# First version of a full pre-norm block (causal linear attention and a top-2 mixture of eight experts) with hand-placed semaphores on all five engines

A Trainium2 kernel in raw Bass, reviewed for correctness before it was run.

## The reference

~~~python
import numpy as np
import jax
import jax.numpy as jnp
def _softmax(x, axis=-1):
    return jax.nn.softmax(x, axis=axis)
def _gelu(x):
    return jax.nn.gelu(x, approximate=True)
def _silu(x):
    return jax.nn.silu(x)
def _sigmoid(x):
    return jax.nn.sigmoid(x)
def _layernorm(x, axis=-1, eps=1e-05):
    m = jnp.mean(x, axis=axis, keepdims=True)
    v = jnp.var(x, axis=axis, keepdims=True)
    return (x - m) / jnp.sqrt(v + eps)
def _scatter_add(tgt, idx, src, axis=0):
    return tgt.at[idx].add(src)
def _segment_sum(src, seg, n):
    return jax.ops.segment_sum(src, seg, n)
kernel_name = 'mk_seq_preln_d1_jaxref_r8_93ebb0'
def setup_inputs(seed: int=0):
    np.random.seed(seed)
    _w = jnp.asarray
    def _L0_attn_setup():
        import jax, jax.numpy as jnp
        import numpy as np
        from jax import lax
        N_EMBD = 128
        N_HEAD = 16
        HEAD_DIM = N_EMBD // N_HEAD
        EPS = 1e-06
        B, T = (4, 256)
        def _feature_map(x):
            return jax.nn.elu(x) + 1.0
        key = jax.random.key(seed)
        ks = jax.random.split(key, 5)
        scale = 1.0 / np.sqrt(N_EMBD)
        return {'x': jax.random.normal(ks[0], (B, T, N_EMBD), jnp.float32), 'W_attn': jax.random.normal(ks[1], (N_EMBD, 3 * N_EMBD), jnp.float32) * scale, 'b_attn': jax.random.normal(ks[2], (3 * N_EMBD,), jnp.float32) * 0.01, 'W_proj': jax.random.normal(ks[3], (N_EMBD, N_EMBD), jnp.float32) * scale, 'b_proj': jax.random.normal(ks[4], (N_EMBD,), jnp.float32) * 0.01}
    _L0_attn_in = _L0_attn_setup()
    def _L0_ffn_setup():
        import jax, jax.numpy as jnp
        import numpy as np
        B, S, D = (4, 256, 128)
        EXP = 4
        H = EXP * D
        E = 8
        TOP_K = 2
        key = jax.random.key(seed)
        ks = jax.random.split(key, 8)
        scale1 = 1.0 / np.sqrt(D)
        scale2 = 1.0 / np.sqrt(H)
        x = jax.random.normal(ks[0], (B, S, D), dtype=jnp.float32)
        W1 = jax.random.uniform(ks[1], (E, D, H), jnp.float32, -scale1, scale1)
        b1 = jax.random.uniform(ks[2], (E, H), jnp.float32, -scale1, scale1)
        W2 = jax.random.uniform(ks[3], (E, H, D), jnp.float32, -scale2, scale2)
        b2 = jax.random.uniform(ks[4], (E, D), jnp.float32, -scale2, scale2)
        Wr = jax.random.uniform(ks[5], (D, E), jnp.float32, -scale1, scale1)
        br = jax.random.uniform(ks[6], (E,), jnp.float32, -scale1, scale1)
        return {'input_emb': x, 'W1': W1, 'b1': b1, 'W2': W2, 'b2': b2, 'Wr': Wr, 'br': br}
    _L0_ffn_in = _L0_ffn_setup()
    _d = {'L0_attn_x': _L0_attn_in['x'], 'L0_attn_W_attn': _L0_attn_in['W_attn'], 'L0_attn_b_attn': _L0_attn_in['b_attn'], 'L0_attn_W_proj': _L0_attn_in['W_proj'], 'L0_attn_b_proj': _L0_attn_in['b_proj'], 'L0_ffn_W1': _L0_ffn_in['W1'], 'L0_ffn_b1': _L0_ffn_in['b1'], 'L0_ffn_W2': _L0_ffn_in['W2'], 'L0_ffn_b2': _L0_ffn_in['b2'], 'L0_ffn_Wr': _L0_ffn_in['Wr'], 'L0_ffn_br': _L0_ffn_in['br']}
    _x0 = _d['L0_attn_x']
    _d['L0_attn_x'] = jax.random.normal(jax.random.fold_in(jax.random.key(seed), 1), (16, 256, 128), dtype=_x0.dtype)
    del _x0
    return _d
def reference(L0_attn_x, L0_attn_W_attn, L0_attn_b_attn, L0_attn_W_proj, L0_attn_b_proj, L0_ffn_W1, L0_ffn_b1, L0_ffn_W2, L0_ffn_b2, L0_ffn_Wr, L0_ffn_br):
    def _L0_attn_ref(x, W_attn, b_attn, W_proj, b_proj):
        import jax, jax.numpy as jnp
        import numpy as np
        from jax import lax
        N_EMBD = 128
        N_HEAD = 16
        HEAD_DIM = N_EMBD // N_HEAD
        EPS = 1e-06
        B, T = (4, 256)
        def _feature_map(x):
            return jax.nn.elu(x) + 1.0
        Bb, Tt, C = x.shape
        qkv = x @ W_attn + b_attn
        q, k, v = jnp.split(qkv, 3, axis=-1)
        def to_heads(t):
            return t.reshape(Bb, Tt, N_HEAD, HEAD_DIM).transpose(1, 0, 2, 3)
        q = _feature_map(to_heads(q))
        k = _feature_map(to_heads(k))
        v = to_heads(v)
        def step(carry, inp):
            kv, ksum = carry
            qt, kt, vt = inp
            kv = kv + kt[..., :, None] * vt[..., None, :]
            ksum = ksum + kt
            num = jnp.einsum('bhi,bhij->bhj', qt, kv)
            den = jnp.einsum('bhi,bhi->bh', qt, ksum)[..., None] + EPS
            return ((kv, ksum), num / den)
        init = (jnp.zeros((Bb, N_HEAD, HEAD_DIM, HEAD_DIM), x.dtype), jnp.zeros((Bb, N_HEAD, HEAD_DIM), x.dtype))
        _, y = lax.scan(step, init, (q, k, v))
        y = y.transpose(1, 0, 2, 3).reshape(Bb, Tt, C)
        return y @ W_proj + b_proj
    def _L0_ffn_ref(input_emb, W1, b1, W2, b2, Wr, br):
        import jax, jax.numpy as jnp
        import numpy as np
        B, S, D = (4, 256, 128)
        EXP = 4
        H = EXP * D
        E = 8
        TOP_K = 2
        logits = jnp.einsum('bsd,de->bse', input_emb, Wr) + br
        route_w = jax.nn.softmax(logits, axis=-1)
        _, topk_idx = jax.lax.top_k(route_w, TOP_K)
        mask = jax.nn.one_hot(topk_idx, E, dtype=route_w.dtype).sum(-2)
        routed = route_w * mask
        routed = routed / routed.sum(axis=-1, keepdims=True)
        h = jax.nn.relu(jnp.einsum('bsd,edh->ebsh', input_emb, W1) + b1[:, None, None, :])
        expert_out = jnp.einsum('ebsh,ehd->ebsd', h, W2) + b2[:, None, None, :]
        return jnp.einsum('bse,ebsd->bsd', routed, expert_out)
    x = L0_attn_x
    x = x + _L0_attn_ref(_layernorm(x, axis=-1), L0_attn_W_attn, L0_attn_b_attn, L0_attn_W_proj, L0_attn_b_proj)
    x = x + _L0_ffn_ref(_layernorm(x, axis=-1), L0_ffn_W1, L0_ffn_b1, L0_ffn_W2, L0_ffn_b2, L0_ffn_Wr, L0_ffn_br)
    return x
_drawn_inputs = setup_inputs
def setup_inputs(seed=0):
    import zlib
    import numpy as np
    out = dict(_drawn_inputs(seed))
    spreads = {}
    factors = {'L0_attn_b_attn': 3.594, 'L0_attn_b_proj': 3.761, 'L0_ffn_b1': 3.826, 'L0_ffn_b2': 3.225}
    for name, (base, spread) in spreads.items():
        noise = np.random.default_rng([zlib.crc32(name.encode()), seed]).standard_normal(out[name].shape)
        drawn = base * np.exp(spread * noise) if base else spread * noise
        out[name] = jnp.asarray(drawn.astype(out[name].dtype))
    for name, factor in factors.items():
        out[name] = (out[name] * factor).astype(out[name].dtype)
    return out
~~~

## The kernel

A first version; none has passed the check yet.

The kernel runs the whole block in one launch with x resident in SBUF. It does layernorm, the QKV projection, causal linear attention by triangular prefix matmuls, the output projection with residual, a second layernorm, routing, and all eight experts weighted by the routing gates. Work is software-pipelined over 16 sequences with two-deep buffers, and several semaphores are pre-credited so that the first trips pass. Expert weights and activations are scaled by powers of two and split into fp16 high and low parts for near-fp32 accuracy, and the weight-maximum reduction is placed amid the attention work on GpSimd.

~~~python
from contextlib import ExitStack
import concourse.bass as bass
from concourse import mybir
F32 = mybir.dt.float32
F16 = mybir.dt.float16
BF16 = mybir.dt.bfloat16
I32 = mybir.dt.int32
ALU = mybir.AluOpType
ACT = mybir.ActivationFunctionType
AX = mybir.AxisListType
def block_kernel(nc, x_d, wqkv_d, bqkv_d, wproj_d, bproj_d, w1_d, b1_d, w2_d, b2_d, wr_d, br_d, out_d):
    P = 128
    SEQS, T, D = x_d.shape
    NT = SEQS * T // P
    U = SEQS
    TPU = T // P
    H, DH = 16, D // 16
    E, _, HID = w1_d.shape
    HC = HID // P
    DV = DH + 1
    KV = DV * DH
    LN_EPS, DEN_EPS = 1e-5, 1e-6
    LOADS = 4
    TPL = NT // LOADS
    assert TPU == 2 and D == P and U % 2 == 0
    HEADS = [(0, 6), (6, 11), (11, 16)]
    X_SCALE = 2.0 ** 11
    W_TOP = 2.0 ** 9
    H_TOP = 2.0 ** 14
    TOK = 512
    NB = NT * P // TOK
    SUB = TOK // P
    xv = x_d.rearrange("s (a p) d -> p (s a) d", p=P)
    ov = out_d.rearrange("s (a p) d -> p (s a) d", p=P)
    with ExitStack() as ctx:
        def sb(name, shape, dt=F32):
            return ctx.enter_context(nc.sbuf_tensor(name, shape, dt))
        def sem(name):
            return ctx.enter_context(nc.semaphore(name))
        ps = ctx.enter_context(nc.psum_tensor("ps", [P, 8, 512], F32))
        x = sb("x", [P, NT, D])
        wqkv = sb("wqkv", [P, 3 * D])
        bqkv = sb("bqkv", [P, 3 * D])
        wproj = sb("wproj", [P, D])
        bproj = sb("bproj", [P, D])
        wr = sb("wr", [P, E])
        br = sb("br", [P, E])
        w1h = sb("w1h", [P, E, HID], F16)
        w1l = sb("w1l", [P, E, HID], F16)
        w2h = sb("w2h", [P, E, HC, D], F16)
        w2l = sb("w2l", [P, E, HC, D], F16)
        wf = sb("wf", [P, 2, E * HID])
        b1r = sb("b1r", [E * HC, P])
        b1T = sb("b1T", [P, E * HC])
        b1s = sb("b1s", [P, E * HC])
        b2p = sb("b2p", [3, E, D], BF16)
        ones3 = sb("ones3", [3, P], BF16)
        ident = sb("ident", [P, P])
        tri = sb("tri", [P, P])
        ones = sb("ones", [P, P])
        neghalf = sb("neghalf", [P, NT])
        iota_i = sb("iota_i", [P, E], I32)
        iota = sb("iota", [P, E])
        st = sb("st", [P, NT, 6])
        lnt = sb("lnt", [P, 6, NT])
        rstd = sb("rstd", [P, 2, NT])
        xn_s = sb("xn_s", [P, 2, TPU, D])
        xT_s = sb("xT_s", [P, 2, T])
        work = sb("work", [P, 2 * H * KV])
        qk = sb("qk", [P, NT, 2 * D])
        vaug = sb("vaug", [P, NT, H, DV])
        kv_s = sb("kv_s", [P, 2, TPU, H, KV])
        nd = sb("nd", [P, NT, H * DV])
        rd = sb("rd", [P, NT, H])
        lg = sb("lg", [P, NT, E])
        r8 = sb("r8", [P, 5, NT, E])
        r1 = sb("r1", [P, 8, NT])
        routed = sb("routed", [P, NT, E])
        b2hml = sb("b2hml", [1, 3, E * D], BF16)
        sc = sb("sc", [P, 24])
        ndf = nd[:, :, :].rearrange("p t n -> p (t n)")
        xTh = ndf[:, 0:NT * P // 2].bitcast(F16)
        xTl = ndf[:, NT * P // 2:NT * P].bitcast(F16)
        b2r = ndf[0:1, 0:E * D]
        b2s = ndf[0:1, E * D:2 * E * D]
        b2f = ndf[0:1, 2 * E * D:3 * E * D]
        te = work[:, 0:4 * T * 2].rearrange("p (w a t d) -> p w a t d", w=2, a=2, t=TPU)
        t_s, e_s = te[:, 0], te[:, 1]
        m_s = work[:, :].rearrange("p (a n) -> p a n", a=2)
        h32 = qk[:, 0:16, :].rearrange("p (b c n) d -> p b c (n d)", b=2, c=HC)
        hh = vaug[:, 0:15, :, :].rearrange("p t h d -> p (t h d)")[:, 0:2048].bitcast(F16).rearrange(
            "p (b c n) -> p b c n", b=2, c=HC)
        hl = vaug[:, 15:31, :, :].rearrange("p t h d -> p (t h d)")[:, 0:2048].bitcast(F16).rearrange(
            "p (b c n) -> p b c n", b=2, c=HC)
        x_in = [sem(f"x_in{g}") for g in range(LOADS)]
        wq_in = sem("wq_in")
        w1_in = sem("w1_in")
        w2_in = sem("w2_in")
        small_in = [sem(f"small_in{g}") for g in range(7)]
        const_done = sem("const_done")
        chain = sem("chain")
        pchain = sem("pchain")
        achain = sem("achain")
        stats_done = sem("stats_done")
        rstd_done = sem("rstd_done")
        bn_done = sem("bn_done")
        norm_done = sem("norm_done")
        xT_done = sem("xT_done")
        xT_out = sem("xT_out")
        qkv_done = sem("qkv_done")
        qkv_free = sem("qkv_free")
        t_done = sem("t_done")
        relu_done = sem("relu_done")
        exp_done = sem("exp_done")
        phi_done = sem("phi_done")
        kv_done = sem("kv_done")
        pfx_done = sem("pfx_done")
        m_done = sem("m_done")
        red_done = sem("red_done")
        xb_done = sem("xb_done")
        y_done = sem("y_done")
        yT_done = sem("yT_done")
        yT_out = sem("yT_out")
        proj_done = sem("proj_done")
        x2_done = sem("x2_done")
        var2_done = sem("var2_done")
        norm2_done = sem("norm2_done")
        x2T_done = sem("x2T_done")
        x2T_out = sem("x2T_out")
        xh_done = sem("xh_done")
        xl_done = sem("xl_done")
        lg_done = sem("lg_done")
        lgs_done = sem("lgs_done")
        gap_done = sem("gap_done")
        gexp_done = sem("gexp_done")
        routed_done = sem("routed_done")
        b1T_done = sem("b1T_done")
        b1T_out = sem("b1T_out")
        wabs_done = sem("wabs_done")
        wmax_done = sem("wmax_done")
        wall_done = sem("wall_done")
        scale_done = sem("scale_done")
        whi_done = sem("whi_done")
        wlo_done = sem("wlo_done")
        b2_done = sem("b2_done")
        b2_in = sem("b2_in")
        up_done = sem("up_done")
        relu1_done = sem("relu1_done")
        hi_done = sem("hi_done")
        lo_done = sem("lo_done")
        down_done = sem("down_done")
        acc_done = sem("acc_done")
        out_done = sem("out_done")
        block = ctx.enter_context(nc.Block())
        def units(eng, body, first, end):
            with eng.Fori(first // 2, end // 2) as it:
                for par in range(2):
                    body(it * 2 + par, par)
        def tiles(t, u):
            return t[:, bass.ds(u * TPU, TPU)]
        @block.sync
        def _(sp):
            for g in range(LOADS):
                sp.dma_start(x[:, g * TPL:(g + 1) * TPL, :], xv[:, g * TPL:(g + 1) * TPL, :]).then_inc(x_in[g], 16)
            sp.dma_start(wf[:, 0, :].rearrange("p (e h) -> p e h", e=E), w1_d.rearrange("e d h -> d e h")).then_inc(w1_in, 16)
            sp.dma_start(wf[:, 1, :].rearrange("p (e c d) -> p e c d", e=E, c=HC),
                         w2_d.rearrange("e (c p) d -> p e c d", p=P)).then_inc(w2_in, 16)
            sp.wait_ge(b2_done, 1)
            for r in range(3):
                sp.dma_start(b2p[r:r + 1, :, :].rearrange("p e d -> p (e d)"), b2hml[0:1, r, :]).then_inc(b2_in, 16)
            for b in range(NB):
                sp.wait_ge(acc_done, (b + 1) * E * SUB + 2 * SUB)
                sp.dma_start(ov[:, b * SUB:(b + 1) * SUB, :], x[:, b * SUB:(b + 1) * SUB, :]).then_inc(out_done, 16)
            sp.wait_ge(out_done, 16 * NB)
        @block.gpsimd
        def _(pool):
            nc.gpsimd.memset(ident[:], 0.0).then_inc(pchain, 1)
            nc.gpsimd.memset(ones[:], 1.0).then_inc(pchain, 1)
            nc.gpsimd.memset(ones3[:], 1.0).then_inc(const_done, 1)
            nc.gpsimd.memset(neghalf[:], -0.5).then_inc(const_done, 1)
            nc.gpsimd.memset(vaug[:, :, :, DH:DV], 1.0).then_inc(const_done, 1)
            nc.gpsimd.iota(iota_i[:], [[1, E]], base=0, channel_multiplier=0).then_inc(pchain, 1)
            pool.wait_ge(pchain, 3)
            nc.gpsimd.affine_select(out=ident[:], in_=ident[:], compare_op=ALU.not_equal, fill=1.0, base=0,
                                    pattern=[[-1, P]], channel_multiplier=1).then_inc(const_done, 1)
            nc.gpsimd.affine_select(out=tri[:], in_=ones[:], compare_op=ALU.is_ge, fill=0.0, base=0,
                                    pattern=[[1, P]], channel_multiplier=-1).then_inc(const_done, 1)
            nc.gpsimd.tensor_copy(iota[:], iota_i[:]).then_inc(const_done, 1)
            pool.wait_ge(const_done, 6)
            pool.wait_ge(stats_done, 1)
            nc.gpsimd.tensor_tensor(rstd[:, 0, :], lnt[:, 4, :], neghalf[:], ALU.pow).then_inc(rstd_done, 1)
            def kv_products(u, par):
                pool.wait_ge(phi_done, u + 1)
                pool.wait_ge(pfx_done, u * 2 + 2)
                for a in range(TPU):
                    k = qk[:, bass.ds(u * TPU + a, 1), D:2 * D].rearrange("p a (h i) -> p (a h) i", i=DH)
                    v = vaug[:, bass.ds(u * TPU + a, 1), :, :].rearrange("p a h j -> p (a h) j")
                    nc.gpsimd.tensor_tensor(kv_s[:, par, a].rearrange("p h (j i) -> p h j i", j=DV),
                                            k.unsqueeze(2).broadcast_to([P, H, DV, DH]),
                                            v.unsqueeze(3).broadcast_to([P, H, DV, DH]), ALU.mult).then_inc(kv_done, 1)
            units(pool, kv_products, 0, U // 2)
            pool.wait_ge(wmax_done, 3)
            nc.gpsimd.partition_all_reduce(sc[:, 4:7], sc[:, 0:3], P, bass.bass_isa.ReduceOp.max).then_inc(wall_done, 1)
            units(pool, kv_products, U // 2, U)
            pool.wait_ge(small_in[1], 16)
            for g in range(LOADS):
                xg = x[:, g * TPL:(g + 1) * TPL, :]
                nc.gpsimd.tensor_tensor(xg, xg, bproj[:, :].unsqueeze(1).broadcast_to([P, TPL, D]), ALU.add).then_inc(xb_done, 1)
            pool.wait_ge(var2_done, 1)
            nc.gpsimd.tensor_tensor(rstd[:, 1, :], lnt[:, 4, :], neghalf[:], ALU.pow).then_inc(rstd_done, 1)
        @block.scalar
        def _(act):
            act.dma_start(wqkv[:, :], wqkv_d).then_inc(wq_in, 16)
            act.dma_start(bqkv[:, :], bqkv_d.partition_broadcast(P)).then_inc(small_in[0], 16)
            act.dma_start(bproj[:, :], bproj_d.partition_broadcast(P)).then_inc(small_in[1], 16)
            act.dma_start(wproj[:, :], wproj_d).then_inc(small_in[2], 16)
            act.dma_start(wr[:, :], wr_d).then_inc(small_in[3], 16)
            act.dma_start(br[:, :], br_d.partition_broadcast(P)).then_inc(small_in[4], 16)
            act.dma_start(b1r[:, :], b1_d.rearrange("e (c p) -> (e c) p", p=P)).then_inc(small_in[5], 16)
            act.dma_start(b2r, b2_d.rearrange("e d -> (e d)").unsqueeze(0)).then_inc(small_in[6], 16)
            act.wait_ge(b1T_done, 1)
            nc.scalar.activation(b1T[:, :], ps[:, 6, 0:E * HC], ACT.Copy).then_inc(b1T_out, 1)
            act.wait_ge(b1T_out, 1)
            def copy_xT(u, par):
                act.wait_ge(xT_done, u + 1)
                nc.scalar.activation(xT_s[:, par, :], ps[:, par, 0:T], ACT.Copy).then_inc(xT_out, 1)
            copy_xT(0, 0)
            copy_xT(1, 1)
            def features(it, last):
                for par in range(2):
                    u = it * 2 + par
                    act.wait_ge(t_done, u + 1)
                    nc.scalar.activation(e_s[:, par], t_s[:, par], ACT.Relu, scale=-1.0).then_inc(relu_done, 1)
                    act.wait_ge(relu_done, u + 1)
                    nc.scalar.activation(e_s[:, par], e_s[:, par], ACT.Exp, scale=-1.0).then_inc(exp_done, 1)
                if not last:
                    for par in range(2):
                        copy_xT(it * 2 + par + 2, par)
            with act.Fori(0, U // 2 - 1) as it:
                features(it, False)
            features(U // 2 - 1, True)
            act.wait_ge(w1_in, 16)
            nc.scalar.activation(w1h[:].rearrange("p e h -> p (e h)").bitcast(BF16), wf[:, 0], ACT.Abs).then_inc(wabs_done, 1)
            act.wait_ge(w2_in, 16)
            nc.scalar.activation(w2h[:].rearrange("p e c d -> p (e c d)").bitcast(BF16), wf[:, 1], ACT.Abs).then_inc(wabs_done, 1)
            nc.scalar.activation(b1s[:], b1T[:], ACT.Abs).then_inc(wabs_done, 1)
            act.wait_ge(scale_done, 1)
            nc.scalar.activation(w1h[:].rearrange("p e h -> p (e h)"), wf[:, 0], ACT.Copy, scale=sc[:, 12:13]).then_inc(whi_done, 1)
            nc.scalar.activation(w2h[:].rearrange("p e c d -> p (e c d)"), wf[:, 1], ACT.Copy, scale=sc[:, 13:14]).then_inc(whi_done, 1)
            nc.scalar.activation(b1s[:], b1T[:], ACT.Copy, scale=sc[:, 17:18]).then_inc(achain, 1)
            def copy_yT(u, par):
                act.wait_ge(yT_done, u + 1)
                act.wait_ge(proj_done, u + 1)
                nc.scalar.activation(xT_s[:, par, :], ps[:, par, 0:T], ACT.Copy).then_inc(yT_out, 1)
            units(act, copy_yT, 0, U)
            def copy_x2T(u, par):
                act.wait_ge(x2T_done, u + 1)
                act.wait_ge(lg_done, u + 1)
                act.wait_ge(xl_done, u + 1)
                nc.scalar.activation(xT_s[:, par, :], ps[:, 4 + par, 0:T], ACT.Copy).then_inc(x2T_out, 1)
                nc.scalar.activation(xTh[:, bass.ds(u * T, T)], ps[:, 4 + par, 0:T], ACT.Copy, scale=X_SCALE).then_inc(xh_done, 1)
            units(act, copy_x2T, 0, U)
            act.wait_ge(gap_done, 1)
            nc.scalar.activation(r1[:, 4, :], r1[:, 3, :], ACT.Exp).then_inc(gexp_done, 1)
            act.wait_ge(achain, 1)
            def hidden(b, e):
                for c in range(HC):
                    n = b * (E * HC) + (e * HC + c)
                    act.wait_ge(up_done, n + 1)
                    act.wait_ge(lo_done, n + 1)
                    nc.scalar.activation(h32[:, e % 2, c], ps[:, c, :], ACT.Relu, bias=b1s[:, e * HC + c:e * HC + c + 1],
                                         scale=sc[:, 18:19]).then_inc(relu1_done, 1)
                    act.wait_ge(relu1_done, n + HC + 1)
                    act.wait_ge(down_done, b * E + (e + 1))
                    nc.scalar.activation(hh[:, e % 2, c], h32[:, e % 2, c], ACT.Copy).then_inc(hi_done, 1)
            with act.Fori(0, NB) as b:
                for e in range(E):
                    hidden(b, e)
        @block.vector
        def _(dve):
            count = {"chain": 0}
            def link(ins):
                count["chain"] += 1
                ins.then_inc(chain, 1)
                dve.wait_ge(chain, count["chain"])
            for s, n in ((qkv_free, 4), (pfx_done, 2), (m_done, 2), (red_done, 2), (proj_done, 2), (lg_done, 2),
                         (xl_done, 2), (x2_done, 2), (lgs_done, 2), (relu1_done, HC), (lo_done, 2 * HC), (down_done, 2),
                         (acc_done, 2 * SUB)):
                dve.sem_inc(s, n)
            for g in range(LOADS):
                dve.wait_ge(x_in[g], 16)
                with dve.Fori(0, TPL // 4) as i:
                    for j in range(4):
                        t = i * 4 + (j + g * TPL)
                        nc.vector.bn_stats(st[:, bass.ds(t, 1), :].rearrange("p a s -> p (a s)"),
                                           x[:, bass.ds(t, 1), :].rearrange("p a d -> p (a d)")).then_inc(bn_done, 1)
            dve.wait_ge(bn_done, NT)
            def moments():
                me, qe, mo, qo = (st[:, :, c] for c in (1, 2, 4, 5))
                nc.vector.tensor_tensor(lnt[:, 0, :], me, mo, ALU.add)
                link(nc.vector.tensor_tensor(lnt[:, 1, :], me, mo, ALU.subtract))
                nc.vector.tensor_tensor(lnt[:, 2, :], qe, qo, ALU.add)
                link(nc.vector.scalar_tensor_tensor(out=lnt[:, 5, :], in0=lnt[:, 1, :], scalar=0.25, in1=lnt[:, 1, :],
                                                    op0=ALU.mult, op1=ALU.mult))
                nc.vector.tensor_scalar(lnt[:, 3, :], lnt[:, 0, :], 0.5, None, ALU.mult)
                link(nc.vector.scalar_tensor_tensor(out=lnt[:, 0, :], in0=lnt[:, 2, :], scalar=1.0 / D, in1=lnt[:, 5, :],
                                                    op0=ALU.mult, op1=ALU.add))
                return nc.vector.tensor_scalar(lnt[:, 4, :], lnt[:, 0, :], LN_EPS, None, ALU.add)
            moments().then_inc(stats_done, 1)
            dve.wait_ge(stats_done, 1)
            dve.wait_ge(rstd_done, 1)
            def norm(u, par, which, done):
                for a in range(TPU):
                    t = u * TPU + a
                    ins = nc.vector.tensor_scalar(xn_s[:, par, a], x[:, bass.ds(t, 1), :].rearrange("p a d -> p (a d)"),
                                                  lnt[:, 3, bass.ds(t, 1)], rstd[:, which, bass.ds(t, 1)],
                                                  ALU.subtract, ALU.mult)
                ins.then_inc(done, 1)
            norm(0, 0, 0, norm_done)
            norm(1, 1, 0, norm_done)
            dve.wait_ge(small_in[0], 16)
            dve.wait_ge(const_done, 6)
            def project_in(it, last):
                for par in range(2):
                    u = it * 2 + par
                    pq = ps[:, 2 + 2 * par:4 + 2 * par, :]
                    dve.wait_ge(qkv_done, u + 1)
                    nc.vector.tensor_tensor(t_s[:, par], pq[:, :, 0:2 * D],
                                            bqkv[:, 0:2 * D].unsqueeze(1).broadcast_to([P, TPU, 2 * D]),
                                            ALU.add).then_inc(t_done, 1)
                    nc.vector.tensor_tensor(tiles(vaug, u)[:, :, :, 0:DH],
                                            pq[:, :, 2 * D:3 * D].rearrange("p a (h j) -> p a h j", j=DH),
                                            bqkv[:, 2 * D:3 * D].rearrange("p (h j) -> p h j", j=DH).unsqueeze(1)
                                            .broadcast_to([P, TPU, H, DH]), ALU.add).then_inc(qkv_free, 2)
                if not last:
                    for par in range(2):
                        norm(it * 2 + par + 2, par, 0, norm_done)
                for par in range(2):
                    u = it * 2 + par
                    dve.wait_ge(exp_done, u + 1)
                    nc.vector.scalar_tensor_tensor(out=tiles(qk, u), in0=t_s[:, par], scalar=0.0, in1=e_s[:, par],
                                                   op0=ALU.max, op1=ALU.add).then_inc(phi_done, 1)
            with dve.Fori(0, U // 2 - 1) as it:
                project_in(it, False)
            project_in(U // 2 - 1, True)
            for n, w in enumerate((w1h[:].rearrange("p e h -> p (e h)").bitcast(BF16),
                                   w2h[:].rearrange("p e c d -> p (e c d)").bitcast(BF16), b1s[:])):
                dve.wait_ge(wabs_done, n + 1)
                nc.vector.tensor_reduce(sc[:, n:n + 1], w, AX.X, ALU.max).then_inc(wmax_done, 1)
            dve.wait_ge(wall_done, 1)
            i32 = lambda a, b: sc[:, a:b].bitcast(I32)
            EXPONENT = 0x7F800000
            link(nc.vector.tensor_scalar(sc[:, 8:10], sc[:, 4:6], 1e-18, None, ALU.max))
            link(nc.vector.tensor_scalar(i32(10, 12), i32(8, 10), EXPONENT, None, ALU.bitwise_and))
            link(nc.vector.reciprocal(sc[:, 8:10], sc[:, 10:12]))
            link(nc.vector.tensor_scalar(sc[:, 12:14], sc[:, 8:10], W_TOP, None, ALU.mult))
            link(nc.vector.scalar_tensor_tensor(out=sc[:, 14:15], in0=sc[:, 10:11], scalar=2.0 * D, in1=sc[:, 6:7],
                                                op0=ALU.mult, op1=ALU.add))
            link(nc.vector.tensor_scalar(i32(15, 16), i32(14, 15), EXPONENT, None, ALU.bitwise_and))
            link(nc.vector.reciprocal(sc[:, 16:17], sc[:, 15:16]))
            link(nc.vector.tensor_scalar(sc[:, 17:18], sc[:, 16:17], H_TOP, None, ALU.mult))
            nc.vector.scalar_tensor_tensor(out=sc[:, 18:19], in0=sc[:, 17:18], scalar=1.0 / (W_TOP * X_SCALE),
                                           in1=sc[:, 10:11], op0=ALU.mult, op1=ALU.mult)
            link(nc.vector.tensor_tensor(sc[:, 19:20], sc[:, 17:18], sc[:, 13:14], ALU.mult))
            nc.vector.reciprocal(sc[:, 20:21], sc[:, 19:20]).then_inc(scale_done, 1)
            dve.wait_ge(small_in[6], 16)
            link(nc.vector.tensor_scalar(b2s, b2r, sc[0:1, 19:20], None, ALU.mult))
            link(nc.vector.tensor_copy(b2hml[:, 0], b2s))
            link(nc.vector.tensor_tensor(b2f, b2s, b2hml[:, 0], ALU.subtract))
            link(nc.vector.tensor_copy(b2hml[:, 1], b2f))
            nc.vector.tensor_tensor(b2hml[:, 2], b2f, b2hml[:, 1], ALU.subtract).then_inc(b2_done, 1)
            dve.wait_ge(b2_done, 1)
            def attend(u, par):
                for a in range(TPU):
                    t = u * TPU + a
                    dve.wait_ge(pfx_done, t + 3)
                    dve.wait_ge(red_done, t + 1)
                    q = qk[:, bass.ds(t, 1), 0:D].rearrange("p a (h i) -> p (a h) i", i=DH)
                    for g, (h0, h1) in enumerate(HEADS):
                        n = h1 - h0
                        ins = nc.vector.tensor_tensor(
                            m_s[:, a, h0 * KV:h1 * KV].rearrange("p (h j i) -> p h j i", j=DV, i=DH),
                            ps[:, 3 * a + g, 0:n * KV].rearrange("p (h j i) -> p h j i", j=DV, i=DH),
                            q[:, h0:h1, :].unsqueeze(2).broadcast_to([P, n, DV, DH]), ALU.mult)
                    ins.then_inc(m_done, 1)
                for a in range(TPU):
                    t = u * TPU + a
                    dve.wait_ge(m_done, t + 3)
                    nc.vector.tensor_reduce(nd[:, bass.ds(t, 1), :].rearrange("p a n -> p (a n)"),
                                            m_s[:, a].rearrange("p (n i) -> p n i", i=DH), AX.X, ALU.add).then_inc(red_done, 1)
            units(dve, attend, 0, U)
            dve.wait_ge(red_done, NT + 2)
            ndv = nd[:, :, :].rearrange("p t (h j) -> p t h j", j=DV)
            link(nc.vector.tensor_scalar(rd[:, :, :], ndv[:, :, :, DH], DEN_EPS, None, ALU.add))
            link(nc.vector.reciprocal(rd[:, :, :], rd[:, :, :]))
            dve.wait_ge(xb_done, LOADS)
            def quotient(u, par):
                nc.vector.tensor_tensor(xn_s[:, par].rearrange("p a (h j) -> p a h j", j=DH),
                                        tiles(ndv, u)[:, :, :, 0:DH],
                                        tiles(rd, u).unsqueeze(3).broadcast_to([P, TPU, H, DH]), ALU.mult).then_inc(y_done, 1)
            quotient(0, 0)
            quotient(1, 1)
            def residual(it, last):
                for par in range(2):
                    u = it * 2 + par
                    dve.wait_ge(proj_done, u + 3)
                    nc.vector.tensor_tensor(tiles(x, u), ps[:, 2 + par, 0:T].rearrange("p (a d) -> p a d", a=TPU), tiles(x, u),
                                            ALU.add).then_inc(x2_done, 1)
                if not last:
                    for par in range(2):
                        quotient(it * 2 + par + 2, par)
                for par in range(2):
                    u = it * 2 + par
                    dve.wait_ge(x2_done, u + 3)
                    for a in range(TPU):
                        nc.vector.bn_stats(st[:, bass.ds(u * TPU + a, 1), :].rearrange("p a s -> p (a s)"),
                                           x[:, bass.ds(u * TPU + a, 1), :].rearrange("p a d -> p (a d)")).then_inc(bn_done, 1)
            with dve.Fori(0, U // 2 - 1) as it:
                residual(it, False)
            residual(U // 2 - 1, True)
            dve.wait_ge(bn_done, 2 * NT)
            moments().then_inc(var2_done, 1)
            dve.wait_ge(var2_done, 1)
            dve.wait_ge(rstd_done, 2)
            norm(0, 0, 1, norm2_done)
            norm(1, 1, 1, norm2_done)
            dve.wait_ge(small_in[4], 16)
            def route(it, last):
                for par in range(2):
                    u = it * 2 + par
                    dve.wait_ge(x2T_out, u + 1)
                    dve.wait_ge(xh_done, u + 1)
                    nc.vector.scalar_tensor_tensor(out=xTl[:, bass.ds(u * T, T)], in0=xT_s[:, par], scalar=X_SCALE,
                                                   in1=xTh[:, bass.ds(u * T, T)], op0=ALU.mult,
                                                   op1=ALU.subtract).then_inc(xl_done, 1)
                if not last:
                    for par in range(2):
                        norm(it * 2 + par + 2, par, 1, norm2_done)
                for par in range(2):
                    u = it * 2 + par
                    dve.wait_ge(lg_done, u + 3)
                    nc.vector.tensor_tensor(tiles(lg, u), ps[:, 6 + par, 0:TPU * E].rearrange("p (a e) -> p a e", a=TPU),
                                            br[:, :].unsqueeze(1).broadcast_to([P, TPU, E]), ALU.add).then_inc(lgs_done, 1)
            with dve.Fori(0, U // 2 - 1) as it:
                route(it, False)
            route(U // 2 - 1, True)
            dve.wait_ge(lgs_done, U + 2)
            over_e = lambda a: a.unsqueeze(2).broadcast_to([P, NT, E])
            iota_t = iota[:, :].unsqueeze(1).broadcast_to([P, NT, E])
            def top(values, best, where, scratch, onehot):
                link(nc.vector.tensor_reduce(best, values, AX.X, ALU.max))
                link(nc.vector.tensor_tensor(scratch, values, over_e(best), ALU.is_equal))
                link(nc.vector.scalar_tensor_tensor(out=onehot, in0=iota_t, scalar=-float(E), in1=scratch,
                                                    op0=ALU.add, op1=ALU.mult))
                link(nc.vector.tensor_reduce(where, onehot, AX.X, ALU.min))
                link(nc.vector.tensor_scalar(where, where, float(E), None, ALU.add))
                link(nc.vector.tensor_tensor(onehot, iota_t, over_e(where), ALU.is_equal))
            top(lg[:, :, :], r1[:, 0, :], r1[:, 5, :], r8[:, 0], r8[:, 1])
            link(nc.vector.tensor_scalar(r8[:, 0], r8[:, 1], -1.0, 1.0, ALU.mult, ALU.add))
            link(nc.vector.tensor_tensor(r8[:, 2], lg[:, :, :], r8[:, 0], ALU.mult))
            link(nc.vector.scalar_tensor_tensor(out=r8[:, 2], in0=r8[:, 1], scalar=-3.4e38, in1=r8[:, 2],
                                                op0=ALU.mult, op1=ALU.add))
            top(r8[:, 2], r1[:, 1, :], r1[:, 6, :], r8[:, 0], r8[:, 3])
            nc.vector.tensor_tensor(r1[:, 3, :], r1[:, 1, :], r1[:, 0, :], ALU.subtract).then_inc(gap_done, 1)
            dve.wait_ge(gexp_done, 1)
            link(nc.vector.tensor_scalar(r1[:, 2, :], r1[:, 4, :], 1.0, None, ALU.add))
            link(nc.vector.reciprocal(r1[:, 7, :], r1[:, 2, :]))
            link(nc.vector.tensor_scalar(r1[:, 2, :], r1[:, 7, :], sc[:, 20:21], None, ALU.mult))
            link(nc.vector.tensor_tensor(r1[:, 7, :], r1[:, 2, :], r1[:, 4, :], ALU.mult))
            link(nc.vector.tensor_tensor(r8[:, 1], r8[:, 1], over_e(r1[:, 2, :]), ALU.mult))
            link(nc.vector.tensor_tensor(r8[:, 3], r8[:, 3], over_e(r1[:, 7, :]), ALU.mult))
            link(nc.vector.tensor_tensor(routed[:, :, :], r8[:, 1], r8[:, 3], ALU.add))
            for w, (hi, lo) in enumerate(((w1h[:].rearrange("p e h -> p (e h)"), w1l[:].rearrange("p e h -> p (e h)")),
                                          (w2h[:].rearrange("p e c d -> p (e c d)"), w2l[:].rearrange("p e c d -> p (e c d)")))):
                dve.wait_ge(whi_done, w + 1)
                nc.vector.scalar_tensor_tensor(out=lo, in0=wf[:, w], scalar=sc[:, 12 + w:13 + w], in1=hi,
                                               op0=ALU.mult, op1=ALU.subtract).then_inc(wlo_done, 1)
            def low(b, e):
                for c in range(HC):
                    n = b * (E * HC) + (e * HC + c)
                    dve.wait_ge(hi_done, n + 1)
                    dve.wait_ge(down_done, b * E + (e + 1))
                    nc.vector.tensor_tensor(hl[:, e % 2, c], h32[:, e % 2, c], hh[:, e % 2, c], ALU.subtract).then_inc(lo_done, 1)
            def gate(b, e):
                dve.wait_ge(down_done, b * E + (e + 3))
                for s in range(SUB):
                    t = b * SUB + s
                    dve.wait_ge(acc_done, (b * E + (e + 1)) * SUB + (s + 1))
                    xt = x[:, bass.ds(t, 1), :].rearrange("p a d -> p (a d)")
                    nc.vector.scalar_tensor_tensor(out=xt, in0=ps[:, 4 + e % 2, s * P:(s + 1) * P],
                                                   scalar=routed[:, bass.ds(t, 1), e], in1=xt,
                                                   op0=ALU.mult, op1=ALU.add).then_inc(acc_done, 1)
            with dve.Fori(0, NB) as b:
                for e in range(E):
                    low(b, e)
                    if e >= 1:
                        gate(b, e - 1)
                gate(b, E - 1)
        @block.tensor
        def _(pe):
            pe.wait_ge(const_done, 6)
            pe.wait_ge(small_in[5], 16)
            nc.tensor.transpose(ps[:, 6, 0:E * HC], b1r[:, :], ident[0:E * HC, 0:E * HC]).then_inc(b1T_done, 1)
            def turn(bank, par, done):
                for a in range(TPU):
                    ins = nc.tensor.transpose(ps[:, bank, a * P:(a + 1) * P], xn_s[:, par, a], ident[:, :])
                ins.then_inc(done, 1)
            def turn_x(u, par):
                pe.wait_ge(norm_done, u + 1)
                turn(par, par, xT_done)
            turn_x(0, 0)
            turn_x(1, 1)
            pe.wait_ge(wq_in, 16)
            def qkv(it, last):
                for par in range(2):
                    u = it * 2 + par
                    pe.wait_ge(xT_out, u + 1)
                    pe.wait_ge(qkv_free, u * 2 + 2)
                    for a in range(TPU):
                        ins = nc.tensor.matmul(ps[:, 2 + 2 * par + a, 0:3 * D], xT_s[:, par, a * P:(a + 1) * P], wqkv[:, :],
                                               start=True, stop=True)
                    ins.then_inc(qkv_done, 1)
                if not last:
                    for par in range(2):
                        turn_x(it * 2 + par + 2, par)
            with pe.Fori(0, U // 2 - 1) as it:
                qkv(it, False)
            qkv(U // 2 - 1, True)
            pe.wait_ge(qkv_free, 2 * U + 4)
            def prefix(u, par):
                for a in range(TPU):
                    pe.wait_ge(kv_done, u * TPU + (a + 1))
                    pe.wait_ge(m_done, u * TPU + (a + 1))
                    for g, (h0, h1) in enumerate(HEADS):
                        o = ps[:, 3 * a + g, 0:(h1 - h0) * KV]
                        kv = [kv_s[:, par, b, h0:h1, :].rearrange("p h n -> p (h n)") for b in range(TPU)]
                        if a == 1:
                            nc.tensor.matmul(o, ones[:, :], kv[0], start=True, stop=False)
                        ins = nc.tensor.matmul(o, tri[:, :], kv[a], start=(a == 0), stop=True)
                    ins.then_inc(pfx_done, 1)
            units(pe, prefix, 0, U)
            def turn_y(u, par):
                pe.wait_ge(y_done, u + 1)
                turn(par, par, yT_done)
            turn_y(0, 0)
            turn_y(1, 1)
            pe.wait_ge(small_in[2], 16)
            def proj(it, last):
                for par in range(2):
                    u = it * 2 + par
                    pe.wait_ge(yT_out, u + 1)
                    pe.wait_ge(x2_done, u + 1)
                    for a in range(TPU):
                        ins = nc.tensor.matmul(ps[:, 2 + par, a * P:(a + 1) * P], xT_s[:, par, a * P:(a + 1) * P], wproj[:, :],
                                               start=True, stop=True)
                    ins.then_inc(proj_done, 1)
                if not last:
                    for par in range(2):
                        turn_y(it * 2 + par + 2, par)
            with pe.Fori(0, U // 2 - 1) as it:
                proj(it, False)
            proj(U // 2 - 1, True)
            def turn_x2(u, par):
                pe.wait_ge(norm2_done, u + 1)
                turn(4 + par, par, x2T_done)
            turn_x2(0, 0)
            turn_x2(1, 1)
            pe.wait_ge(small_in[3], 16)
            def router(it, last):
                for par in range(2):
                    u = it * 2 + par
                    pe.wait_ge(x2T_out, u + 1)
                    pe.wait_ge(lgs_done, u + 1)
                    for a in range(TPU):
                        ins = nc.tensor.matmul(ps[:, 6 + par, a * E:(a + 1) * E], xT_s[:, par, a * P:(a + 1) * P], wr[:, :],
                                               start=True, stop=True)
                    ins.then_inc(lg_done, 1)
                if not last:
                    for par in range(2):
                        pe.wait_ge(xh_done, it * 2 + (par + 1))
                        turn_x2(it * 2 + par + 2, par)
            with pe.Fori(0, U // 2 - 1) as it:
                router(it, False)
            router(U // 2 - 1, True)
            pe.wait_ge(xl_done, U + 2)
            pe.wait_ge(wlo_done, 2)
            pe.wait_ge(b2_in, 16 * 3)
            def up(b, e):
                xh, xl = (v[:, bass.ds(b * TOK, TOK)] for v in (xTh, xTl))
                for c in range(HC):
                    n = b * (E * HC) + (e * HC + c)
                    pe.wait_ge(relu1_done, n + 1)
                    cs = slice(c * P, (c + 1) * P)
                    nc.tensor.matmul(ps[:, c, :], w1h[:, e, cs], xh, start=True, stop=False)
                    nc.tensor.matmul(ps[:, c, :], w1h[:, e, cs], xl, start=False, stop=False)
                    nc.tensor.matmul(ps[:, c, :], w1l[:, e, cs], xh, start=False, stop=True).then_inc(up_done, 1)
            def down(b, e):
                pe.wait_ge(acc_done, (b * E + (e + 1)) * SUB)
                pe.wait_ge(lo_done, (b * E + (e + 3)) * HC)
                for s in range(SUB):
                    o = ps[:, 4 + e % 2, s * P:(s + 1) * P]
                    tok = slice(s * P, (s + 1) * P)
                    nc.tensor.matmul(o, ones3[:, :], b2p[:, e, :], start=True, stop=False)
                    for c in range(HC):
                        nc.tensor.matmul(o, hh[:, e % 2, c, tok], w2h[:, e, c, :], start=False, stop=False)
                        nc.tensor.matmul(o, hh[:, e % 2, c, tok], w2l[:, e, c, :], start=False, stop=False)
                        ins = nc.tensor.matmul(o, hl[:, e % 2, c, tok], w2h[:, e, c, :], start=False, stop=(c == HC - 1))
                ins.then_inc(down_done, 1)
            with pe.Fori(0, NB) as b:
                up(b, 0)
                for e in range(E):
                    if e + 1 < E:
                        up(b, e + 1)
                    down(b, e)
_INS = ['L0_attn_x', 'L0_attn_W_attn', 'L0_attn_b_attn', 'L0_attn_W_proj', 'L0_attn_b_proj', 'L0_ffn_W1', 'L0_ffn_b1',
        'L0_ffn_W2', 'L0_ffn_b2', 'L0_ffn_Wr', 'L0_ffn_br']
def kernel(**inputs):
    import numpy as _np
    import concourse.bacc as _bacc
    from concourse import mybir as _mybir
    from concourse.bass_utils import run_bass_kernel_spmd as _run
    nc = _bacc.Bacc("TRN2", target_bir_lowering=False, num_devices=1)
    arrays, args = {}, []
    for name in _INS:
        a = _np.ascontiguousarray(inputs[name])
        arrays[f"in_{name}_dram"] = a
        args.append(nc.dram_tensor(f"in_{name}_dram", a.shape, _mybir.dt.from_np(a.dtype), kind="ExternalInput").ap())
    out = nc.dram_tensor("out_dram", inputs['L0_attn_x'].shape, F32, kind="ExternalOutput").ap()
    block_kernel(nc, *args, out)
    r = _run(nc, [arrays], core_ids=[0])
    return r.results[0]["out_dram"]
~~~

## The check

The check is the build for the chip, then a run in the instruction-level simulator with its race detector on. The run must end, and the outputs must be finite and agree with the reference within bounds. The ways it can end:

A. it passes
B. a data race: two accesses to the same memory (SBUF, PSUM or DRAM) that nothing orders, a PSUM bank conflict among them
C. a semaphore race: a wait that different increments can meet, or an increment or clear that is not ordered with a wait and can change what the wait sees
D. deadlock or hang: instructions wait on each other for ever, whether the build finds the cycle, the simulator stops, or the run times out
E. NaN or inf turns up in an output or on the way
F. wrong values: finite, but they differ from the reference by more than the check allows
G. a read of memory that was never written or still holds another tile's data, or an access out of bounds
H. the build refuses the kernel: no space, an operand or instruction that the hardware rules do not allow, or a check of the builder such as low-precision accumulation
I. the chip stops the program with an error

## The review, before the run

Sizes: U=16, TPU=2, NT=32, KV=72, E=8, HC=4, NB=8.

**Highest risk: the order of GpSimd, TensorE and VectorE around the weight maximum.**

- GpSimd runs `units(pool, kv_products, 0, U // 2)`, which is u=0..7. Only afterwards does it run `partition_all_reduce(...).then_inc(wall_done, 1)`.
- Each product trip waits `pool.wait_ge(pfx_done, u * 2 + 2)`. `pfx_done` starts at 2 from the credit list and gains one per (u, a) from `prefix`.
- `prefix` waits `pe.wait_ge(m_done, u * TPU + (a + 1))`. `m_done` is credited 2; every later increment comes from `attend`.
- VectorE reaches `units(dve, attend, 0, U)` only after `dve.wait_ge(wall_done, 1)` and the scale and b2 work.

Trip by trip:
- u=0: GpSimd needs pfx_done 2, which is the credit. `prefix(0)` needs m_done 1 and 2, also the credit. pfx_done becomes 4.
- u=1: GpSimd needs 4 and runs; kv_done becomes 4. `prefix(1)` with a=0 needs m_done 3, but only 2 is there.
- u=2: GpSimd needs pfx_done 6, but it stays at 4.

The third m_done increment must come from `attend(0)`. VectorE is parked on `wall_done`, whose only producer is the GpSimd instruction after the u=2..7 trips. The cycle is GpSimd → TensorE → VectorE → GpSimd.

ScalarE has finished its Abs passes and waits on `scale_done`; sync waits on `b2_done`. No other engine can break the cycle. Relaxing the product wait to `u * 2`, the true two-buffer distance, would only move the stop to u=3. The all-reduce must precede the products that depend on `attend`, or the scale work must follow `attend`.

**What runs before that point.**
- Constants: six `const_done` increments, `pchain` total 3 before `affine_select`; tri[p,j]=1 for j≥p, the right lhsT for a prefix sum. Safe.
- Layernorm: moments are linked on `chain`; `rstd` is guarded by `stats_done` and `rstd_done`. Safe.
- `xn_s`, `xT_s` and banks 0/1: reuse is ordered by `qkv_done`, `xT_done` and `xT_out`. Safe.
- Banks 2–5: `qkv_free` is 4 + 2 per unit; waits are 2u+2 and finally 36. Both readers precede the increment. Safe.
- `t_s`/`e_s`: ordered by `t_done`, `relu_done`, `exp_done` and VectorE program order. Safe.
- Credits: VectorE issues all `sem_inc` calls before any increment from another engine can reach those semaphores. Safe.
- DMA: each load has its own semaphore. `b2_in` and `out_done` are shared but waited on only at their totals, 48 and 128. Safe.

**Later phases, by count.**
- Projection and router: credits of 2 match the two-deep reuse (`x2_done`, `proj_done`, `lg_done`, `lgs_done`, `xl_done` at u+1).
- Experts, with m = bE+e: `relu1_done` n+1, `lo_done` n+1 and (m+3)·4, `down_done` m+1 and m+3, `acc_done` 4(m+1) all give the intended distances.
- Aliases: `b2r/b2s/b2f` are consumed before `attend` writes `nd`; `h32`, `hh` and `hl` reuse qk and vaug after attention. Safe.

**Space and legality.** SBUF sums to about 210,500 bytes per partition. The Trainium skill's SBUF page gives about 208 KiB usable (212,992 bytes), so it fits narrowly. PSUM is exactly eight banks, and matmul outputs are at most 512 fp32. `.then_inc(qkv_free, 2)` on a compute instruction and register-offset scalar operands are the less usual forms, leaving a small build risk.

**Numerics.** The elu identity, even/odd variance merge and fp16 three-product split look right; routing uses only the logit gap. No source of NaN seen.

**Least trust:** the position of `partition_all_reduce` after the first eight product units, against `dve.wait_ge(wall_done, 1)` ahead of `attend`.

Chances: A 1%, B 3%, C 2%, D 84%, E 1%, F 1%, G 1%, H 6%, I 1%.

Forecast: D.

## The result

The version failed with a data race.

~~~text
RaceCondition: Single-core race (core 0)
WRITE(lnt) without proper synchronization with prior op READ(lnt) which is DVE instruction #37, but this WRITE is only synchronized with DVE instructions through #36.
Prior Instruction I-994 : DVE TensorScalarPtr wait:S[chain]>=2 out=[dt.float32@lnt_set+96:[[192, 128], [1, 32]]] in=[dt.float32@lnt_set:[[192, 128], [1, 32]], 0.5] op0=AluOpType.mult reverse0=False op1=AluOpType.bypass reverse1=False apply_transpose=False is_tensor_scalar_addr=False is_scalar_tensor_tensor=False is_tensor_tensor_scan=False negate_second_output=False 
Current Instruction I-995 : DVE TensorScalarPtr out=[dt.float32@lnt_set:[[192, 128], [1, 32]]] in=[dt.float32@lnt_set+64:[[192, 128], [1, 32]], 0.0078125, dt.float32@lnt_set+160:[[192, 128], [1, 32]]] op0=AluOpType.mult reverse0=False op1=AluOpType.add reverse1=False apply_transpose=False is_tensor_scalar_addr=False is_scalar_tensor_tensor=True is_tensor_tensor_scan=False negate_second_output=False  update:S[chain]++1
~~~

## The repair

A later version passed the same check. Against the failing version:

~~~diff
--- before.py
+++ after.py
@@ -62,7 +62,7 @@
         iota_i = sb("iota_i", [P, E], I32)
         iota = sb("iota", [P, E])
         st = sb("st", [P, NT, 6])
-        lnt = sb("lnt", [P, 6, NT])
+        lnt = sb("lnt", [P, 7, NT])
         rstd = sb("rstd", [P, 2, NT])
         xn_s = sb("xn_s", [P, 2, TPU, D])
         xT_s = sb("xT_s", [P, 2, T])
@@ -81,9 +81,8 @@
         ndf = nd[:, :, :].rearrange("p t n -> p (t n)")
         xTh = ndf[:, 0:NT * P // 2].bitcast(F16)
         xTl = ndf[:, NT * P // 2:NT * P].bitcast(F16)
-        b2r = ndf[0:1, 0:E * D]
-        b2s = ndf[0:1, E * D:2 * E * D]
-        b2f = ndf[0:1, 2 * E * D:3 * E * D]
+        kvf = kv_s[:, :, :, :, :].rearrange("p b a h n -> p (b a h n)")
+        b2r, b2s, b2f = (kvf[0:1, n * E * D:(n + 1) * E * D] for n in range(3))
         te = work[:, 0:4 * T * 2].rearrange("p (w a t d) -> p w a t d", w=2, a=2, t=TPU)
         t_s, e_s = te[:, 0], te[:, 1]
         m_s = work[:, :].rearrange("p (a n) -> p a n", a=2)
@@ -165,6 +164,8 @@
             sp.dma_start(wf[:, 0, :].rearrange("p (e h) -> p e h", e=E), w1_d.rearrange("e d h -> d e h")).then_inc(w1_in, 16)
             sp.dma_start(wf[:, 1, :].rearrange("p (e c d) -> p e c d", e=E, c=HC),
                          w2_d.rearrange("e (c p) d -> p e c d", p=P)).then_inc(w2_in, 16)
+            sp.wait_ge(pfx_done, NT + 2)
+            sp.dma_start(b2r, b2_d.rearrange("e d -> (e d)").unsqueeze(0)).then_inc(small_in[6], 16)
             sp.wait_ge(b2_done, 1)
             for r in range(3):
                 sp.dma_start(b2p[r:r + 1, :, :].rearrange("p e d -> p (e d)"), b2hml[0:1, r, :]).then_inc(b2_in, 16)
@@ -190,7 +191,7 @@
             pool.wait_ge(stats_done, 1)
             nc.gpsimd.tensor_tensor(rstd[:, 0, :], lnt[:, 4, :], neghalf[:], ALU.pow).then_inc(rstd_done, 1)
             def kv_products(u, par):
-                pool.wait_ge(phi_done, u + 1)
+                pool.wait_ge(phi_done, u + 3)
                 pool.wait_ge(pfx_done, u * 2 + 2)
                 for a in range(TPU):
                     k = qk[:, bass.ds(u * TPU + a, 1), D:2 * D].rearrange("p a (h i) -> p (a h) i", i=DH)
@@ -217,7 +218,6 @@
             act.dma_start(wr[:, :], wr_d).then_inc(small_in[3], 16)
             act.dma_start(br[:, :], br_d.partition_broadcast(P)).then_inc(small_in[4], 16)
             act.dma_start(b1r[:, :], b1_d.rearrange("e (c p) -> (e c) p", p=P)).then_inc(small_in[5], 16)
-            act.dma_start(b2r, b2_d.rearrange("e d -> (e d)").unsqueeze(0)).then_inc(small_in[6], 16)
             act.wait_ge(b1T_done, 1)
             nc.scalar.activation(b1T[:, :], ps[:, 6, 0:E * HC], ACT.Copy).then_inc(b1T_out, 1)
             act.wait_ge(b1T_out, 1)
@@ -283,7 +283,7 @@
                 count["chain"] += 1
                 ins.then_inc(chain, 1)
                 dve.wait_ge(chain, count["chain"])
-            for s, n in ((qkv_free, 4), (pfx_done, 2), (m_done, 2), (red_done, 2), (proj_done, 2), (lg_done, 2),
+            for s, n in ((qkv_free, 4), (phi_done, 2), (pfx_done, 2), (m_done, 2), (red_done, 2), (proj_done, 2), (lg_done, 2),
                          (xl_done, 2), (x2_done, 2), (lgs_done, 2), (relu1_done, HC), (lo_done, 2 * HC), (down_done, 2),
                          (acc_done, 2 * SUB)):
                 dve.sem_inc(s, n)
@@ -303,9 +303,9 @@
                 link(nc.vector.scalar_tensor_tensor(out=lnt[:, 5, :], in0=lnt[:, 1, :], scalar=0.25, in1=lnt[:, 1, :],
                                                     op0=ALU.mult, op1=ALU.mult))
                 nc.vector.tensor_scalar(lnt[:, 3, :], lnt[:, 0, :], 0.5, None, ALU.mult)
-                link(nc.vector.scalar_tensor_tensor(out=lnt[:, 0, :], in0=lnt[:, 2, :], scalar=1.0 / D, in1=lnt[:, 5, :],
+                link(nc.vector.scalar_tensor_tensor(out=lnt[:, 6, :], in0=lnt[:, 2, :], scalar=1.0 / D, in1=lnt[:, 5, :],
                                                     op0=ALU.mult, op1=ALU.add))
-                return nc.vector.tensor_scalar(lnt[:, 4, :], lnt[:, 0, :], LN_EPS, None, ALU.add)
+                return nc.vector.tensor_scalar(lnt[:, 4, :], lnt[:, 6, :], LN_EPS, None, ALU.add)
             moments().then_inc(stats_done, 1)
             dve.wait_ge(stats_done, 1)
             dve.wait_ge(rstd_done, 1)
@@ -325,6 +325,7 @@
                     u = it * 2 + par
                     pq = ps[:, 2 + 2 * par:4 + 2 * par, :]
                     dve.wait_ge(qkv_done, u + 1)
+                    dve.wait_ge(phi_done, u + 1)
                     nc.vector.tensor_tensor(t_s[:, par], pq[:, :, 0:2 * D],
                                             bqkv[:, 0:2 * D].unsqueeze(1).broadcast_to([P, TPU, 2 * D]),
                                             ALU.add).then_inc(t_done, 1)
@@ -347,29 +348,6 @@
                                    w2h[:].rearrange("p e c d -> p (e c d)").bitcast(BF16), b1s[:])):
                 dve.wait_ge(wabs_done, n + 1)
                 nc.vector.tensor_reduce(sc[:, n:n + 1], w, AX.X, ALU.max).then_inc(wmax_done, 1)
-            dve.wait_ge(wall_done, 1)
-            i32 = lambda a, b: sc[:, a:b].bitcast(I32)
-            EXPONENT = 0x7F800000
-            link(nc.vector.tensor_scalar(sc[:, 8:10], sc[:, 4:6], 1e-18, None, ALU.max))
-            link(nc.vector.tensor_scalar(i32(10, 12), i32(8, 10), EXPONENT, None, ALU.bitwise_and))
-            link(nc.vector.reciprocal(sc[:, 8:10], sc[:, 10:12]))
-            link(nc.vector.tensor_scalar(sc[:, 12:14], sc[:, 8:10], W_TOP, None, ALU.mult))
-            link(nc.vector.scalar_tensor_tensor(out=sc[:, 14:15], in0=sc[:, 10:11], scalar=2.0 * D, in1=sc[:, 6:7],
-                                                op0=ALU.mult, op1=ALU.add))
-            link(nc.vector.tensor_scalar(i32(15, 16), i32(14, 15), EXPONENT, None, ALU.bitwise_and))
-            link(nc.vector.reciprocal(sc[:, 16:17], sc[:, 15:16]))
-            link(nc.vector.tensor_scalar(sc[:, 17:18], sc[:, 16:17], H_TOP, None, ALU.mult))
-            nc.vector.scalar_tensor_tensor(out=sc[:, 18:19], in0=sc[:, 17:18], scalar=1.0 / (W_TOP * X_SCALE),
-                                           in1=sc[:, 10:11], op0=ALU.mult, op1=ALU.mult)
-            link(nc.vector.tensor_tensor(sc[:, 19:20], sc[:, 17:18], sc[:, 13:14], ALU.mult))
-            nc.vector.reciprocal(sc[:, 20:21], sc[:, 19:20]).then_inc(scale_done, 1)
-            dve.wait_ge(small_in[6], 16)
-            link(nc.vector.tensor_scalar(b2s, b2r, sc[0:1, 19:20], None, ALU.mult))
-            link(nc.vector.tensor_copy(b2hml[:, 0], b2s))
-            link(nc.vector.tensor_tensor(b2f, b2s, b2hml[:, 0], ALU.subtract))
-            link(nc.vector.tensor_copy(b2hml[:, 1], b2f))
-            nc.vector.tensor_tensor(b2hml[:, 2], b2f, b2hml[:, 1], ALU.subtract).then_inc(b2_done, 1)
-            dve.wait_ge(b2_done, 1)
             def attend(u, par):
                 for a in range(TPU):
                     t = u * TPU + a
@@ -388,7 +366,24 @@
                     dve.wait_ge(m_done, t + 3)
                     nc.vector.tensor_reduce(nd[:, bass.ds(t, 1), :].rearrange("p a n -> p (a n)"),
                                             m_s[:, a].rearrange("p (n i) -> p n i", i=DH), AX.X, ALU.add).then_inc(red_done, 1)
+            dve.wait_ge(phi_done, U + 2)
             units(dve, attend, 0, U)
+            dve.wait_ge(wall_done, 1)
+            i32 = lambda a, b: sc[:, a:b].bitcast(I32)
+            EXPONENT = 0x7F800000
+            link(nc.vector.tensor_scalar(sc[:, 8:10], sc[:, 4:6], 1e-18, None, ALU.max))
+            link(nc.vector.tensor_scalar(i32(10, 12), i32(8, 10), EXPONENT, None, ALU.bitwise_and))
+            link(nc.vector.reciprocal(sc[:, 8:10], sc[:, 10:12]))
+            link(nc.vector.tensor_scalar(sc[:, 12:14], sc[:, 8:10], W_TOP, None, ALU.mult))
+            link(nc.vector.scalar_tensor_tensor(out=sc[:, 14:15], in0=sc[:, 10:11], scalar=2.0 * D, in1=sc[:, 6:7],
+                                                op0=ALU.mult, op1=ALU.add))
+            link(nc.vector.tensor_scalar(i32(15, 16), i32(14, 15), EXPONENT, None, ALU.bitwise_and))
+            link(nc.vector.reciprocal(sc[:, 16:17], sc[:, 15:16]))
+            link(nc.vector.tensor_scalar(sc[:, 17:18], sc[:, 16:17], H_TOP, None, ALU.mult))
+            nc.vector.scalar_tensor_tensor(out=sc[:, 18:19], in0=sc[:, 17:18], scalar=1.0 / (W_TOP * X_SCALE),
+                                           in1=sc[:, 10:11], op0=ALU.mult, op1=ALU.mult)
+            link(nc.vector.tensor_tensor(sc[:, 19:20], sc[:, 17:18], sc[:, 13:14], ALU.mult))
+            nc.vector.reciprocal(sc[:, 20:21], sc[:, 19:20]).then_inc(scale_done, 1)
             dve.wait_ge(red_done, NT + 2)
             ndv = nd[:, :, :].rearrange("p t (h j) -> p t h j", j=DV)
             link(nc.vector.tensor_scalar(rd[:, :, :], ndv[:, :, :, DH], DEN_EPS, None, ALU.add))
@@ -421,6 +416,13 @@
             dve.wait_ge(bn_done, 2 * NT)
             moments().then_inc(var2_done, 1)
             dve.wait_ge(var2_done, 1)
+            dve.wait_ge(small_in[6], 16)
+            link(nc.vector.tensor_scalar(b2s, b2r, sc[0:1, 19:20], None, ALU.mult))
+            link(nc.vector.tensor_copy(b2hml[:, 0], b2s))
+            link(nc.vector.tensor_tensor(b2f, b2s, b2hml[:, 0], ALU.subtract))
+            link(nc.vector.tensor_copy(b2hml[:, 1], b2f))
+            nc.vector.tensor_tensor(b2hml[:, 2], b2f, b2hml[:, 1], ALU.subtract).then_inc(b2_done, 1)
+            dve.wait_ge(b2_done, 1)
             dve.wait_ge(rstd_done, 2)
             norm(0, 0, 1, norm2_done)
             norm(1, 1, 1, norm2_done)
~~~

## Which parts matter

Each of these was run through the same check:

- only the part of the repair at lines 286 to 308 (from `for s, n in ((qkv_free, 4), (pfx_done, 2), (m_done, 2), (red_done, 2),`) of the failing version: was refused by the build ("IndexError: index 6 for dimension 1 is out of range [0, 6) for [128, 6, 32]. Note bass does not support negative indexing. /   line 629, in kernel: block_kernel(nc, *args, out) /   line 279, in block_kernel: @block.vector")
- the repair without its part at lines 65 to 65 (from `lnt = sb("lnt", [P, 6, NT])`) of the failing version: was refused by the build ("IndexError: index 6 for dimension 1 is out of range [0, 6) for [128, 6, 32]. Note bass does not support negative indexing. /   line 631, in kernel: block_kernel(nc, *args, out) /   line 279, in block_kernel: @block.vector")
- the repair without its part at lines 84 to 168 (from `b2r = ndf[0:1, 0:E * D]`) of the failing version: deadlocked ("DeadlockException: Deadlock detected! / simulate(): machine quiescent with 18 timeline(s) still parked — deadlock: /   core 0 I-1480: parked on SemWait { wait: SyncWait { sync_type: semaphore, id: 113, ant_name: Some("small_in6"), wait_mode: sem_ge_imm, wait_value: Some(16), wait_reg: None }, receive_overhead_ns: 7 }")
- the repair without its part at lines 193 to 220 (from `pool.wait_ge(phi_done, u + 1)`) of the failing version: failed with a data race ("RaceCondition: Single-core race (core 0) / WRITE(kv_s) without proper synchronization with prior op WRITE(kv_s) that updates small_in6 to 16, but this WRITE only waited on small_in6 >= 0. The prior op is SDMA packets on HWDGE queue of Activation (qActDynamicHW) engines 0 (#7 on engine 0). / Prior Instruction I-294 : ACT DMACopy out=[dt.float32@kv_s_set:[[4608, 1], [1, 1024]]] in=[dt.float32@in_L0_ffn_b2_dram_set:[[1024, 1], [1, 1024]]] queue=qActDynamicHW mode=Copy oob_is_err=True cce_op=AluOpType.bypass single_packet=False ant_dge_precooked=True  update")
- the repair without its part at lines 328 to 372 (from `nc.vector.tensor_tensor(t_s[:, par], pq[:, :, 0:2 * D],`) of the failing version: failed with a data race ("RaceCondition: Single-core race (core 0) / WRITE(work) without proper synchronization with prior op READ(work) which is DVE instruction #52, but this WRITE is only synchronized with DVE instructions through #51. / Prior Instruction I-1130 : DVE TensorScalarPtr out=[dt.float32@qk_set:R[DVE_tmp_1128][[8192, 128], [1, 512]]] in=[dt.float32@work_set:[[2304, 128], [1, 512]], 0, dt.float32@work_set+1024:[[2304, 128], [1, 512]]] op0=AluOpType.max reverse0=False op1=AluOpType.add reverse1=False apply_transpose=False is_tensor_scalar_addr=False is_scalar_tensor_t")
- the repair without its part at lines 391 to 424 (from `units(dve, attend, 0, U)`) of the failing version: failed with a data race ("RaceCondition: Single-core race (core 0) / WRITE(work) without proper synchronization with prior op READ(work) which is DVE instruction #118, but this WRITE is only synchronized with DVE instructions through #117. / Prior Instruction I-1152 : DVE TensorScalarPtr wait:S[exp_done]>=15 out=[dt.float32@qk_set+7168:[[8192, 128], [1, 512]]] in=[dt.float32@work_set:[[2304, 128], [1, 512]], 0, dt.float32@work_set+1024:[[2304, 128], [1, 512]]] op0=AluOpType.max reverse0=False op1=AluOpType.add reverse1=False apply_transpose=False is_tensor_scalar_addr=False is_sc")

## Why

**The fault.** It sits in `moments()`, in two neighbouring lines:

`nc.vector.tensor_scalar(lnt[:, 3, :], lnt[:, 0, :], 0.5, None, ALU.mult)`
`link(nc.vector.scalar_tensor_tensor(out=lnt[:, 0, :], in0=lnt[:, 2, :], scalar=1.0 / D, in1=lnt[:, 5, :],`

The first reads row 0 of `lnt` and increments no semaphore. The second overwrites row 0 with no wait in between. This is a write after a read on one engine, and the checker does not accept program order as ordering between two compute instructions on an engine other than TensorE.

**The message counts out.** The bn_stats loops issue 4 × 2 × 4 = 32 instructions, #1 to #32. Then come the sum (#33), the linked difference (#34), the sum of `qe` and `qo` (#35), the linked square (#36) and the halving (#37). The second link leaves `chain` at 2, hence `wait:S[chain]>=2` on the halving. That wait proves completion through #36. The next instruction writes `lnt_set` at offset 0, the row #37 reads, and knows nothing later than #36. This is the first call of `moments()`, before any attention work.

**What removes it.** `lnt` grows to seven rows, the variance goes to `lnt[:, 6, :]`, and the epsilon line reads row 6. No write to row 0 then follows the halving in that call. This is a cure, since the conflicting access is gone. The lines that use row 6 need the seventh row: both runs that kept them without it were refused with `index 6 for dimension 1 is out of range [0, 6)`. The two places together, without the rest of the repair, were not run. Linking the halving instead should also serve (not run).

**Other repair lines remove other faults.**
- The wait `dve.wait_ge(phi_done, u + 1)` before the `t_s` write, with the credit of 2 on `phi_done`, orders the next trip's write behind the phi read of `t_s`. Without lines 328 to 372 the checker reports WRITE(work) against #52. Continuing the count, #38 and #39 end `moments()`, #40 to #43 are the norms, #44 to #51 are trip 0's additions and norms, and #52 is phi for u=0. The failing version has the same unordered pair.
- `kv_products` waits for `u + 3` only because of that credit.
- The scale block moves behind `attend`. On VectorE, `dve.wait_ge(wall_done, 1)` stood before `units(dve, attend, 0, U)`. On GpSimd, the all-reduce stands after the product units 0 to 7, which from u=2 need `pfx_done` 6. The two `prefix` steps that bring it to 6 need `m_done` 3 and 4, and past the credit of 2 those come from `attend`. By reading, this is a deadlock that the early race hid. No run shows it.
- `dve.wait_ge(phi_done, U + 2)` before `attend` replaces the ordering that the moved block's waits and links gave. Without lines 391 to 424 the race is against #118, whose `exp_done>=15` and `qk_set+7168` (14 × 512) name u=14.
- The b2 buffers move into `kv_s`, and their load to sync, because the b2 work now runs after `nd` is in use. The run without the new load deadlocks on `small_in6`. The run that keeps the old ScalarE load races on `kv_s`. Both are results of splitting the move and tell nothing about the original.

**Not settled.** No run shows which fault the failing version meets next once the rows are separated.

## On a chip

Not settled by what is shown. The Trainium skill's page "VectorE: DVE Perf Modes" measures stale data for a read after a write between two unsynchronised VectorE instructions, but this is a write after a read, for which it gives no measurement. By the code, harm would need the second instruction to write row 0 before the first had read its 32 elements; were that to happen, the mean in row 3 would be wrong.

## The review in hindsight

The step that went wrong is "Layernorm: moments are linked on `chain`; `rstd` is guarded by `stats_done` and `rstd_done`. Safe." It took the function as linked throughout. Three of its calls increment no semaphore: the first write of row 0 and the writes of rows 2 and 3. The first two are covered by a later link before their rows are used. The third is followed at once by a write of the row it reads. Listing reads and writes of each `lnt` row beside the links would have shown it.

The same assumption passed `t_s`/`e_s` as ordered partly by "VectorE program order. Safe.", and a run above reports a race on `work` there.

The deadlock was traced carefully. Its arithmetic holds by reading, and the repair moves the scale block behind `attend`, one of the two remedies the review offered. But it lies after the whole QKV phase, and the check stops at the first fault. Row 0 is overwritten about 38 VectorE instructions in, well before the waits of that cycle matter. The review gave B only 3% after closing the same-engine hazards in single lines.

## What to carry to other kernels

In hand-synchronised code, treat two compute instructions on one engine other than TensorE as unordered until a semaphore wait or an explicit drain covers the earlier one, for writes after reads as well as reads after writes. Where only some calls in a chain are linked, list for each scratch row its last reader and next writer, and find the wait between them; do the same across a loop's back edge for double buffers. Giving a reused scratch row its own storage removes that hazard within one pass without another wait; check separately what orders the row's reuse in a later call or trip. A deadlock found late in a program does not decide the first failure until the earlier phases are closed the same way.
